# A change to a kernel

A Trainium2 kernel in raw Bass. Each change is traced through the code before it is run; then its result is given, and at the end why.

## The inputs

The reference program's inputs, by name, type and shape:

~~~text
L0_attn_hidden_states: float32 [16, 512, 256]
L0_attn_in_proj_w: float32 [1024, 256]
L0_attn_conv_w: float32 [512, 64, 4]
L0_attn_conv_b: float32 [512]
L0_attn_ln_g: float32 [512]
L0_attn_ln_b: float32 [512]
L0_attn_fc_w: float32 [256, 512]
L0_attn_fc_b: float32 [256]
L0_attn_cproj_w: float32 [512, 256]
L0_attn_cproj_b: float32 [512]
L0_attn_out_w: float32 [256, 512]
L0_ffn_wf: float32 [256, 256]
L0_ffn_uf: float32 [256, 256]
L0_ffn_bf: float32 [256]
L0_ffn_wi: float32 [256, 256]
L0_ffn_ui: float32 [256, 256]
L0_ffn_bi: float32 [256]
L0_ffn_wc: float32 [256, 256]
L0_ffn_uc: float32 [256, 256]
L0_ffn_bc: float32 [256]
L0_ffn_wo: float32 [256, 256]
L0_ffn_uo: float32 [256, 256]
L0_ffn_bo: float32 [256]
L0_ffn_in_c: float32 [256]
L0_c: float32 [16, 256]
L0_wmod: float32 [256, 1536]
L1_attn_w_qkv: float32 [256, 768]
L1_attn_w_out: float32 [256, 256]
L1_attn_head_scales: float32 [16]
L1_attn_head_dirs: float32 [16, 8]
L1_ffn_Wr: float32 [256, 8]
L1_ffn_br: float32 [8]
L1_ffn_W_up: float32 [4, 256, 682]
L1_ffn_b_up: float32 [4, 682]
L1_ffn_W_down: float32 [8, 682, 256]
L1_ffn_b_down: float32 [8, 256]
L1_c: float32 [16, 256]
L1_wmod: float32 [256, 1536]
~~~

## The kernel

This version passes the check below. Parts that the changes do not touch are left out, as marked.

~~~python
from contextlib import ExitStack
import numpy as np
import concourse.bass as bass
from concourse import mybir
F32 = mybir.dt.float32
F32R = mybir.dt.float32r
BF16 = mybir.dt.bfloat16
I32 = mybir.dt.int32
U32 = mybir.dt.uint32
ALU = mybir.AluOpType
ACT = mybir.ActivationFunctionType
AX = mybir.AxisListType
P = 128
NB = 16
T = 512
TT = T // P
D = 256
DK = D // P
NT = NB * TT
INNER = 512
IK = INNER // P
# ... lines 22 to 24 left out
SHIFT_A, SCALE_A, GATE_A, SHIFT_B, SCALE_B, GATE_B = 0, 2, 4, 6, 8, 10
class Signal:
    def __init__(self, ctx, nc, name, per=1, before=0):
        self.sem = ctx.enter_context(nc.semaphore(name))
        self.per, self.before = per, before
    def __call__(self, i, k):
        return self.sem, i * self.per + (self.before + k)
# ... lines 32 to 35 left out
def program(nc, t, out):
    with ExitStack() as outer:
        def keep(name, shape, dt=F32):
            return outer.enter_context(nc.sbuf_tensor(name, shape, dt))
        ps = outer.enter_context(nc.psum_tensor("psum", [P, 8, BANK], F32))
        mem = {
            "x": keep("x_residual", [P, NT, D]),
            "ident": keep("ident", [P, P]),
            "mod0": keep("mod0", [P, 12, NB]),
            "mod1": keep("mod1", [P, 12, NB]),
            "neg_half": keep("neg_half", [P, TT]),
# ... lines 47 to 62 left out
        def sb(name, shape, dt=F32):
            return ctx.enter_context(nc.sbuf_tensor(name, shape, dt))
        def sem(name):
            return ctx.enter_context(nc.semaphore(name))
# ... lines 67 to 70 left out
        mod = [mem["mod0"], mem["mod1"]]
        loaded, consts, silu_done, mod_done, raw, signed = (
            sem(n) for n in ("md_loaded", "md_consts", "md_silu", "md_product", "md_raw", "md_signed"))
        block = ctx.enter_context(nc.Block())
        @block.sync
        def _(sp):
            for l in range(2):
                sp.dma_start(cT[l][:, :, :], t[f"L{l}_cT"].rearrange("(k p) b -> p k b", p=P)).then_inc(loaded, 16)
                sp.dma_start(wmod[l][:, :, :], t[f"L{l}_wmod"].rearrange("(k p) n -> p k n", p=P)).then_inc(loaded, 16)
            sp.dma_start(mem["ident"][:, :], t["ident"]).then_inc(loaded, 16)
            sp.wait_ge(loaded, 5 * 16)
        @block.scalar
        def _(act):
            act.wait_ge(loaded, 5 * 16)
            for l in range(2):
                act.activation(silu_c[l][:, :, :], cT[l][:, :, :], ACT.Silu).then_inc(silu_done, 1)
        @block.tensor
        def _(pe):
            for l in range(2):
                pe.wait_ge(silu_done, l + 1)
                for j in range(12):
                    for k in range(DK):
                        last = pe.matmul(ps[:, l, j * NB:(j + 1) * NB], wmod[l][:, k, j * P:(j + 1) * P],
                                         silu_c[l][:, k, :], start=(k == 0), stop=(k == DK - 1))
                last.then_inc(mod_done, 1)
# ... lines 96 to 120 left out
        def sb(name, shape, dt=F32):
            return ctx.enter_context(nc.sbuf_tensor("mw_" + name, shape, dt))
        def sem(name):
            return ctx.enter_context(nc.semaphore("mw_" + name))
# ... lines 125 to 135 left out
        x_in, big, small = sem("x"), sem("big"), sem("small")
        scaled, consts, folded, hi, comb = (sem(n) for n in ("scaled", "consts", "folded", "hi", "comb"))
        block = ctx.enter_context(nc.Block())
# ... lines 139 to 209 left out
    x, ident, mod = mem["x"], mem["ident"], mem["mod0"]
    with ExitStack() as ctx:
        def sb(name, shape, dt=F32):
            return ctx.enter_context(nc.sbuf_tensor(name, shape, dt))
        def pair(name, shape):
            return sb(name + "_hi", shape, F32R), sb(name + "_lo", shape, F32R)
        def signal(name, per=1, before=0):
            return Signal(ctx, nc, "mx_" + name, per, before)
# ... lines 218 to 226 left out
        ones = sb("ones", [P, P], F32R)
# ... lines 228 to 233 left out
        var_eps = sb("var_eps", [P, TT])
        rstd = sb("rstd", [P, TT])
# ... lines 236 to 239 left out
        gate = sb("gate", [P, IK, T])
# ... lines 241 to 254 left out
        s_stat, s_mom, s_eps = signal("stat", TT), signal("moments", TT), signal("eps")
        s_pow, s_xn = signal("rstd"), signal("xn", TT)
        lnt, hTf, hTh, hTl = signal("ln_turned"), signal("hT_full", DK), signal("hT_hi", DK), signal("hT_lo", DK)
        hp, hh, hl = signal("h_product", IK), signal("h_hi", IK), signal("h_lo", IK)
        gp, gs = signal("gate_product", IK), signal("gate_silu", IK)
# ... lines 260 to 265 left out
        block = ctx.enter_context(nc.Block())
# ... lines 267 to 353 left out
        def _(pe):
            pe_turn_ln(pe, 0)
            pe_h(pe, 0, True)
            body(pe, 0, True, False)
            with pe.Fori(1, NB - 1) as i:
                body(pe, i, False, False)
            body(pe, NB - 1, False, True)
            pe_turn_out(pe, NB - 1)
# ... lines 362 to 454 left out
            pool.tensor_tensor(rstd[:, :], var_eps[:, :], mem["neg_half"][:, :], ALU.pow).then_inc(s_pow.sem, 1)
# ... lines 456 to 463 left out
        def _(pool):
            pool_rstd(pool, 0)
            with pool.Fori(0, NB - 1) as i:
                pool_body(pool, i, False)
            pool_body(pool, NB - 1, True)
# ... lines 469 to 522 left out
        def _(act):
            act_hT(act, 0, True)
            act_h_hi(act, 0, True)
            act_body(act, 0, True, False)
            with act.Fori(1, NB - 1) as i:
                act_body(act, i, False, False)
            act_body(act, NB - 1, False, True)
def recurrent_stage(nc, t, ps, mem):
    x, ident, mod = mem["x"], mem["ident"], mem["mod0"]
    STEPS = NB
    with ExitStack() as ctx:
        def sb(name, shape, dt=F32):
            return ctx.enter_context(nc.sbuf_tensor("rc_" + name, shape, dt))
        def pair(name, shape):
            return sb(name + "_hi", shape, F32R), sb(name + "_lo", shape, F32R)
        def signal(name, per=1, before=0):
            return Signal(ctx, nc, "rc_" + name, per, before)
# ... lines 540 to 545 left out
        def signal(name, per=1, before=0):
            return Signal(ctx, nc, "rc_" + name, per, before)
        with ExitStack() as ctx_w:
# ... lines 549 to 551 left out
            small, hi, lo, start = (ctx_w.enter_context(nc.semaphore("rcw_" + n)) for n in ("small", "hi", "lo", "start"))
            with nc.Block() as block:
                @block.sync
                def _(sp):
                    for n, name in enumerate(names):
                        if n >= len(full):
                            sp.wait_ge(lo, n - len(full) + 1)
                        sp.dma_start(full[n % len(full)][:, :, :],
                                     t[name + "T"].rearrange("(k p) n -> p k n", p=P)).then_inc(loaded[n], 16)
                        if n == 0:
                            for j, b in enumerate(("bf", "bi", "bc", "bo")):
                                sp.dma_start(bias[:, j, :], t[b]).then_inc(small, 16)
                            sp.dma_start(in_c[:, :], t["in_c"]).then_inc(small, 16)
                    sp.wait_ge(small, 5 * 16)
                @block.scalar
                def _(act):
                    for n, name in enumerate(names):
                        act.wait_ge(loaded[n], 16)
                        act.activation(w[name][0][:, :, :], full[n % len(full)][:, :, :], ACT.Copy).then_inc(hi, 1)
                @block.vector
                def _(dve):
                    dve.wait_ge(small, 5 * 16)
                    dve.tensor_copy(c[:, :, :], in_c[:, :].unsqueeze(2).to_broadcast([P, DK, T])).then_inc(start, 1)
                    for n, name in enumerate(names):
                        dve.wait_ge(hi, n + 1)
                        dve.tensor_tensor(w[name][1][:, :, :], full[n % len(full)][:, :, :],
                                          w[name][0][:, :, :].bitcast(F32), ALU.subtract).then_inc(lo, 1)
                    dve.wait_ge(start, 1)
                    dve.wait_ge(lo, len(names))
        with ExitStack() as ctx:
# ... lines 582 to 594 left out
            s_pow, s_xn = sig("rstd"), sig("xn", TT)
            lnt, hTf, hTh, hTl = sig("ln_turned"), sig("hT_full", DK), sig("hT_hi", DK), sig("hT_lo", DK)
            up, ga = sig("gate_product", 3 * DK), sig("gate", 3 * DK)
# ... lines 598 to 695 left out
            def _(dve):
                dve_layer_norm(dve, 0, True)
                dve_c_lo(dve, -1)
                dve_hT_lo(dve, 0)
                dve_layer_norm(dve, 1, False)
                with dve.Fori(0, STEPS - 2) as i:
                    dve_step(dve, i, False)
                    dve_layer_norm(dve, i + 2, False)
                dve_step(dve, STEPS - 2, False)
                dve_step(dve, STEPS - 1, True)
            def pool_rstd(pool, i):
                pool.wait_ge(*s_eps(i, 1))
                pool.tensor_tensor(rstd[:, :], var_eps[:, :], mem["neg_half"][:, :], ALU.pow).then_inc(s_pow.sem, 1)
# ... lines 709 to 714 left out
            def _(pool):
                pool_rstd(pool, 0)
                pool_rstd(pool, 1)
                with pool.Fori(0, STEPS - 2) as i:
                    pool_new(pool, i)
                    pool_rstd(pool, i + 2)
                pool_new(pool, STEPS - 2)
                pool_new(pool, STEPS - 1)
            def act_hT(act, i):
                act.wait_ge(*lnt(i, 1))
                act.nop(nofuse=True)
                for f in range(DK):
                    act.activation(hT[:, f, :], bank(SIDE + f), ACT.Identity,
                                   bias=mod[:, SHIFT_B + f, bass.ds(i, 1)],
                                   scale=mod[:, SCALE_B + f, bass.ds(i, 1)]).then_inc(hTf.sem, 1)
# ... lines 730 to 756 left out
            def _(act):
                act_c_hi(act, -1)
                act_hT(act, 0)
                act_out(act, 0)
                with act.Fori(0, STEPS - 1) as i:
                    act_step(act, i, False)
                act_step(act, STEPS - 1, True)
                act.wait_ge(*cop(0, 1))
                act.activation(out_c[:, :, :], ps[:, SIDE:SIDE + 2, :], ACT.Copy).then_inc(coe.sem, 1)
                act.wait_ge(*coe(0, 1))
        with ExitStack() as ctx:
            z = [sb2(ctx, nc, f"rt_z{n}", [P, DK, T]) for n in range(2)]
            d = [sb2(ctx, nc, f"rt_d{n}", [P, DK, T]) for n in range(2)]
            zs, th, sc, tu, ad = (Signal(ctx, nc, "rt_" + n, 2) for n in ("sum", "tanh", "gated", "turned", "added"))
# ... lines 771 to 790 left out
            def _(act):
                def step(i, u, first):
# ... lines 793 to 798 left out
                    for m in range(DK):
                        last = act.activation(d[u][:, m, :], d[u][:, m, :], ACT.Copy,
                                              scale=mod[:, GATE_B + m, bass.ds(2 * i + u, 1)])
# ... lines 802 to 824 left out
            def _(dve):
                with dve.Fori(0, NB // 2) as i:
                    for u in range(2):
                        dve.wait_ge(*tu(i, u + 1))
                        tiles = x[:, bass.ds((2 * i + u) * TT, TT), :]
                        dve.tensor_tensor(tiles, tiles, ps[:, 2 * u:2 * u + 2, :].rearrange(
                            "p k (a d) -> p (k a) d", a=2), ALU.add).then_inc(ad.sem, 1)
                dve.wait_ge(*ad(NB // 2 - 1, 2))
def sb2(ctx, nc, name, shape, dt=F32):
    return ctx.enter_context(nc.sbuf_tensor(name, shape, dt))
# ... lines 835 to 837 left out
NG = HEADS // GROUP
# ... lines 839 to 842 left out
LOADS = ((0, (0, 3), slice(0, 1)), (0, (3, 5), slice(1, 2)), (0, (5, 6), slice(2, 3)),
         (1, (0, 3), slice(0, 3)), (1, (3, 5), slice(0, 2)), (1, (5, 6), slice(0, 1)))
N_STORES = 2 * 3 * 2
STACK = len(Q_PARTS) * HD
def attention_weights(nc, t, ps, mem, wq, wk, wv, wo, ident_b, mask_q, mask_k):
    with ExitStack() as ctx:
        def sb(name, shape, dt=F32):
            return ctx.enter_context(nc.sbuf_tensor("aw_" + name, shape, dt))
        def sem(name):
            return ctx.enter_context(nc.semaphore("aw_" + name))
# ... lines 853 to 857 left out
        small, big, fold, prod, hi, lo, const = (sem(n) for n in ("small", "big", "fold", "prod", "hi", "lo", "const"))
        block = ctx.enter_context(nc.Block())
        @block.sync
        def _(sp):
            sp.dma_start(dirs[:, :], t["head_dirs"]).then_inc(small, 16)
            sp.dma_start(scales[:, :], t["head_scales"]).then_inc(small, 16)
            sp.dma_start(f_qT[:, :, :], t["wqT"].rearrange("(k p) n -> p k n", p=P)).then_inc(small, 16)
            for n, f in enumerate((f_k, f_v)):
                sp.dma_start(f[:, :, :], t["w_qkv"][:, (n + 1) * D:(n + 2) * D].rearrange(
                    "(k p) n -> p k n", p=P)).then_inc(big, 16)
            sp.dma_start(f_o[:, :, :], t["w_out1"].rearrange("(k p) n -> p k n", p=P)).then_inc(big, 16)
            sp.dma_start(masks[:, :, :], t["masks"].rearrange("n p m -> p n m")).then_inc(big, 16)
# ... lines 870 to 878 left out
                dve.scalar_tensor_tensor(d, mem["ident"][:, :], ATT_SCALE, d, ALU.mult, ALU.add).then_inc(fold, 1)
# ... lines 880 to 882 left out
            dve.tensor_copy(ident_b[:, :], mem["ident"][:, :]).then_inc(const, 1)
# ... lines 884 to 891 left out
        def _(act):
            for n, (f, w) in enumerate(((f_q, wq), (f_k, wk), (f_v, wv), (f_o, wo))):
                if n == 0:
                    act.wait_ge(fold, 5)
                if n == 1:
                    act.wait_ge(big, 64)
                act.activation(w[0][:, :, :], f[:, :, :], ACT.Copy).then_inc(hi, 1)
# ... lines 899 to 911 left out
def attention_stage(nc, t, ps, mem):
    x, ident, mod = mem["x"], mem["ident"], mem["mod1"]
    with ExitStack() as ctx:
        def sb(name, shape, dt=F32):
            return ctx.enter_context(nc.sbuf_tensor("at_" + name, shape, dt))
        def pair(name, shape):
            return sb(name + "_hi", shape, F32R), sb(name + "_lo", shape, F32R)
        def signal(name, per=1, before=0):
            return Signal(ctx, nc, "at_" + name, per, before)
# ... lines 921 to 929 left out
        var_eps, rstd = sb("var_eps", [P, TT]), sb("rstd", [P, TT])
# ... lines 931 to 952 left out
        s_stat, s_mom, s_eps = signal("stat", TT), signal("moments", TT), signal("eps")
        s_pow, s_xn = signal("rstd"), signal("xn", TT)
# ... lines 955 to 957 left out
        stored = signal("stored", 16 * N_STORES)
        loaded = [signal(f"loaded{g}", 16 * len(LOADS)) for g in range(NG)]
# ... lines 960 to 965 left out
        block = ctx.enter_context(nc.Block())
# ... lines 967 to 1163 left out
        def dve_norm(dve, b, first=False):
# ... lines 1165 to 1184 left out
        def dve_neg_max(dve, b, g, first=False):
# ... lines 1186 to 1303 left out
        def act_hT(act, b):
# ... lines 1305 to 1308 left out
            for f in range(DK):
                act.activation(hT[:, f, :], bank((SIDE_A, SIDE_B)[f]), ACT.Identity,
                               bias=mod[:, SHIFT_A + f, bass.ds(b, 1)],
                               scale=mod[:, SCALE_A + f, bass.ds(b, 1)]).then_inc(hTf.sem, 1)
# ... lines 1313 to 1327 left out
        def act_delta(act, b, m):
            act.wait_ge(*wp(b, m + 1))
            act.nop(nofuse=True)
            act.activation(delta[:, m, :], bank((SIDE_A, SIDE_B)[m]), ACT.Copy,
                           scale=mod[:, GATE_A + m, bass.ds(b, 1)]).then_inc(dl.sem, 1)
# ... lines 1333 to 1369 left out
            pool.tensor_tensor(rstd[:, :], var_eps[:, :], mem["neg_half"][:, :], ALU.pow).then_inc(s_pow.sem, 1)
# ... lines 1371 to 1376 left out
        def _(pool):
            pool_rstd(pool, 0)
            pool_rstd(pool, 1)
            pool_qk3(pool, 0)
            with pool.Fori(0, NB - 2) as i:
                pool_qk3(pool, i + 1)
                pool_rstd(pool, i + 2)
            pool_qk3(pool, NB - 1)
        def sp_store(sp, b, side):
            if side == 0 and not (isinstance(b, int) and b == 0):
                sp.wait_ge(*loaded[NG - 1](b - 1, loaded[0].per))
            sp.wait_ge(*q3(b, 2 * side + 2))
            for j in range(3):
                for m in range(2):
                    sp.dma_start(parts_dram[side, j, :, 8 * m:8 * m + 8, :].rearrange("c h t -> h c t"),
                                 qk_parts[side][:, j, m, :]).then_inc(stored.sem, 16)
        def sp_load(sp, b, g):
            if not (isinstance(b, int) and b == 0):
                sp.wait_ge(*stp(b - 1, 3 * GROUP * (g + 1)))
            if g == 0:
                sp.wait_ge(*stored(b, stored.per))
            for side, n, parts in LOADS:
# ... lines 1399 to 1401 left out
                sp.dma_start((q_stack, k_stack)[side][n[0] * HD:n[1] * HD, GROUP * g:GROUP * (g + 1), :], src
                             ).then_inc(loaded[g].sem, 16)
# ... lines 1404 to 1423 left out
        def _(sp):
            sp_store(sp, 0, 0)
            sp_store(sp, 0, 1)
            sp.wait_ge(const.sem, 4)
            for g in range(NG):
                sp_load(sp, 0, g)
            sp_row(sp, 0, 0)
            with sp.Fori(0, NB - 1) as i:
                sp_batch(sp, i, False)
            sp_batch(sp, NB - 1, True)
EXPERTS = 8
CAP = NB * T // EXPERTS
SLOTS = CAP // P
CHUNKS = CAP // T
FF = 682
FK = -(-FF // P)
PER_GROUP = 2
# ... lines 1441 to 1448 stand in the diff
            return ctx.enter_context(nc.sbuf_tensor("ro_" + name, shape, dt))
# ... lines 1450 to 1490 stand in the diff
                last.then_inc(lnt.sem, 1)
            def route(b, u, first):
                pe.wait_ge(*hTf(b, 1))
                for n in range(TT):
                    for k in range(DK):
# ... lines 1496 to 1501 stand in the diff
                    for f in range(DK):
                        last = pe.transpose(ps[:, 4 * u + 2 + n // 2, (n % 2) * D + f * P:(n % 2) * D + (f + 1) * P],
# ... lines 1504 to 1509 stand in the diff
            turn(2, 0, False)
            route(1, 1, True)
            with pe.Fori(1, NB // 2 - 1) as i:
# ... lines 1513 to 1520 left out
        def _(dve):
            def statistics(b, u):
# ... lines 1523 to 1530 left out
                dve.tensor_scalar(var_eps[u][:, :], moments[u][:, :, 1], EPS, None, ALU.add).then_inc(s_eps.sem, 1)
            def norm(b, u, first):
                if not first:
                    dve.wait_ge(*lnt(b - 2, 1))
                dve.wait_ge(*s_pow(b, 1))
                for n in range(TT):
                    tile = x[:, bass.ds(b * TT + n, 1), :].rearrange("p a d -> p (a d)")
                    dve.tensor_scalar(xn[u][:, n, :], tile, moments[u][:, n, 0:1], rstd[u][:, n:n + 1],
                                      ALU.subtract, ALU.mult).then_inc(s_xn.sem, 1)
            def keep_logits(b, u):
                dve.wait_ge(*lgp(b, 1))
# ... lines 1542 to 1548 stand in the diff
            norm(0, 0, True)
            dve.wait_ge(*s_xn(0, TT))
            statistics(2, 0)
            norm(1, 1, True)
            with dve.Fori(0, NB // 2 - 2) as i:
# ... lines 1554 to 1564 left out
                keep_logits(b + u, u)
            for u in range(2):
                keep_logits(b + 2 + u, u)
# ... lines 1568 to 1578 stand in the diff
                act.wait_ge(*lnt(b, 1))
                if not first:
                    act.wait_ge(*bp(b - 2, 1))
                act.nop(nofuse=True)
                for f in range(DK):
                    last = act.activation(hT[u][:, f, :], ps[:, 4 * u + f, :], ACT.Identity,
                                          bias=mod[:, SHIFT_B + f, bass.ds(b, 1)],
# ... lines 1586 to 1594 stand in the diff
            modulate(1, 1, True)
            keep_h(0, 0, True)
            modulate(2, 0, False)
            keep_h(0, 1, True)
            with act.Fori(1, NB // 2 - 1) as i:
                modulate(2 * i + 1, 1, False)
                keep_h(i, 0, False)
                modulate(2 * i + 2, 0, False)
                keep_h(i, 1, False)
# ... lines 1604 to 1610 stand in the diff
            return ctx.enter_context(nc.sbuf_tensor("ch_" + name, shape, dt))
        def sem(name):
            return ctx.enter_context(nc.semaphore("ch_" + name))
        top, total = sb("top", [P, NT]), sb("total", [P, NT])
        prob = sb("prob", [P, NT, EXPERTS])
        by_expert = sb("by_expert", [P, TT, EXPERTS, SEQ])
# ... lines 1617 to 1619 left out
        same, before = sb("same", [P, P]), sb("before", [P, P])
# ... lines 1621 to 1623 left out
        ones = sb("ones", [P, T])
# ... lines 1625 to 1632 left out
        low_b = sb("low_b", [P, TT, EXPERTS, SEQ], BF16)
        p_col = sb("p_col", [P, 1])
        tile_no = sb("tile_no", [P, TT, SEQ])
        one_hot = sb("one_hot", [P, SEQ * EXPERTS * SLOTS])
        facts = sb("facts", [P, TT, SEQ, EXPERTS, 2, SLOTS], BF16)
        match = [sb(f"match{j}", [P, EXPERTS, P], BF16) for j in range(TT)]
        number = sb("number", [P, EXPERTS, SLOTS])
        consts, s, e1, turned, cnt, counted, made, took, done = (sem(n) for n in (
# ... lines 1641 to 1647 stand in the diff
        steps = {}
        @block.sync
        def _(sp):
            for dst, name in ((bits_i, "bits_i"), (bits_f, "bits_f"), (same, "same_expert"), (before, "before"),
# ... lines 1652 to 1663 stand in the diff
            act.activation(prob[:, :, :], prob[:, :, :], ACT.Exp).then_inc(e1, 1)
        @block.vector
        def _(dve):
# ... lines 1667 to 1671 left out
            then(dve.tensor_reduce(top[:, :], logits[:, :, :], AX.X, ALU.max))
            then(dve.tensor_tensor(prob[:, :, :], logits[:, :, :], top[:, :].unsqueeze(2).to_broadcast([P, NT, EXPERTS]),
# ... lines 1674 to 1687 left out
            dve.wait_ge(consts, 16 * n_consts)
# ... lines 1689 to 1692 left out
            with dve.Fori(0, BITS) as i:
                if True:
# ... lines 1695 to 1700 left out
                    dve.tensor_scalar(step[:, :], ps[:, 1, 0:1], float(CAP), bits_f[:, bass.ds(i, 1)], ALU.is_ge,
                                      ALU.mult).then_inc(s, 1)
# ... lines 1703 to 1757 left out
        def _(pe):
# ... lines 1759 to 1763 left out
            pe.wait_ge(consts, 16 * n_consts)
# ... lines 1765 to 1767 left out
            pe.wait_ge(s, steps["counts"])
            pe.matmul(ps[:, 2, 0:1], same[:, :], counts[:, 0:1], start=True, stop=True)
            pe.matmul(ps[:, 3, 0:1], before[:, :], counts[:, 1:2], start=True, stop=True).then_inc(turned, 1)
            pe.wait_ge(s, steps["upto"])
            pe.matmul(ps[:, 4, 0:1], before[:, :], upto[:, T - 1:T], start=True, stop=True).then_inc(turned, 1)
            pe.wait_ge(s, steps["place"])
# ... lines 1774 to 1776 left out
            pe.wait_ge(s, steps["facts"])
            def add_up(c, first, final):
                for j in range(TT):
                    pe.wait_ge(m_sems[j], c + 1)
                    for e in range(EXPERTS):
                        w = 2 * SLOTS
                        rhs = facts[:, j, bass.ds(c, 1), e, :, :].rearrange("p c v a -> p (c v a)")
                        last = pe.matmul(ps[:, 6, e * w:(e + 1) * w], match[j][:, e, :], rhs,
                                         start=(first and j == 0 and e == 0), stop=(final and j == TT - 1),
                                         skip_group_check=True)
                    last.then_inc(u_sems[j], 1)
                if final:
                    pe.wait_ge(u_sems[TT - 1], SEQ)
            add_up(0, True, False)
            with pe.Fori(1, SEQ - 1) as c:
# ... lines 1792 to 1798 stand in the diff
        def sb(name, shape, dt=F32):
            return ctx.enter_context(nc.sbuf_tensor("ex_" + name, shape, dt))
        def pair(name, shape):
            return sb(name + "_hi", shape, F32R), sb(name + "_lo", shape, F32R)
        def signal(name, per=1, before=0):
            return Signal(ctx, nc, "ex_" + name, per, before)
        f_up = sb("f_up", [P, DK, FK * P])
        f_down = [sb(f"f_down{e}", [P, FK, D]) for e in range(PER_GROUP)]
        w_up = pair("w_up", [P, DK, FK * P])
        w_down = [pair(f"w_down{e}", [P, FK, D]) for e in range(PER_GROUP)]
        b_up = sb("b_up", [P, GROUPS, FK])
        b_down = sb("b_down", [P, EXPERTS, D])
        tok = [sb(f"tok{u}", [P, TT, ROW]) for u in range(2)]
        tok_s = pair("tok", [P, DK, T])
        mid = [sb(f"mid{n}", [P, T]) for n in range(3)]
        mid_s = pair("mid", [P, FK, T])
        summed = sb("summed", [P, TT, D])
        result = [sb(f"result{u}", [P, TT, D]) for u in range(2)]
        small = signal("small")
        up_in, dn_in = signal("up_loaded", 16), [signal(f"down_loaded{e}", 16) for e in range(PER_GROUP)]
# ... lines 1819 to 1825 stand in the diff
        def up_bank(f):
            return ps[:, 2 + f % 3, :]
        @block.gpsimd
        def _(pool):
            def gather(n, e, c, u, first):
                if not first:
                    pool.wait_ge(*rs(n - 2, TT))
                    pool.nop(nofuse=True)
                for a in range(TT):
                    pool.indirect_dma_start(
                        out=tok[u][:, a, :], out_offset=None, in_=rows_dram[:, :],
                        in_offset=bass.IndirectOffsetOnAxis(ap=index[:, e, c * TT + a:c * TT + a + 1], axis=0)
                    ).then_inc(gath[u].sem, 16)
            def scatter(n, e, c, u, first):
                pool.wait_ge(*rs(n, TT))
                if not first:
                    pool.wait_ge(*scat(n - 1, 16 * TT))
# ... lines 1843 to 1849 stand in the diff
            gather(*order[0], True)
            gather(*order[1], True)
# ... lines 1852 to 1855 left out
            pool.wait_ge(*scat(len(order) - 1, 16 * TT))
        @block.sync
        def _(sp):
            sp.dma_start(b_up[:, :, :], t["b_up"]).then_inc(small.sem, 16)
            sp.dma_start(b_down[:, :, :], t["b_down"].partition_broadcast(P)).then_inc(small.sem, 16)
            def load(g, first):
                if not first:
                    sp.wait_ge(*ul(g - 1, 1))
                sp.dma_start(f_up[:, :, :], t["w_up"][bass.ds(g, 1), :, :].rearrange("g (k p) n -> p (g k) n", p=P)
                             ).then_inc(up_in.sem, 16)
                for e in range(PER_GROUP):
                    if not first:
                        sp.wait_ge(*dlo(g - 1, e + 1))
                    sp.dma_start(f_down[e][:, :, :], t["w_down"][bass.ds(g * PER_GROUP + e, 1), :, :].rearrange(
                        "g (k p) n -> p (g k) n", p=P)).then_inc(dn_in[e].sem, 16)
# ... lines 1871 to 1874 left out
        def _(pe):
            def turn(n, u, gathers, first):
                pe.wait_ge(gath[u].sem, gathers)
# ... lines 1878 to 1883 left out
            def inner(n, g, first):
                pe.wait_ge(*tl(n, DK))
                pe.wait_ge(*ul(g, 1))
                for f in range(FK):
                    if f >= 3:
                        pe.wait_ge(*si(n, f - 2))
                    elif not first:
                        pe.wait_ge(*si(n - 1, FK - 2 + f))
# ... lines 1892 to 1894 left out
                    last.then_inc(up.sem, 1)
            def outer(n, g, e, first):
                pe.wait_ge(*ml(n, FK))
                pe.wait_ge(*dlo(g, e + 1))
                for a in range(TT):
                    if a % 2 == 0 and not first:
                        pe.wait_ge(*sm(n - 1, a + 2))
# ... lines 1902 to 1905 left out
                    if a % 2:
                        last.then_inc(dp.sem, 1)
# ... lines 1908 to 1920 left out
        def _(dve):
# ... lines 1922 to 1924 left out
                                  ALU.subtract).then_inc(ul.sem, 1)
            def split_down(g, e):
# ... lines 1927 to 1932 stand in the diff
                    dve.tensor_tensor(tok_s[1][:, f, :], ps[:, f, :], tok_s[0][:, f, :].bitcast(F32),
                                      ALU.subtract).then_inc(tl.sem, 1)
            def group(g, first, final):
# ... lines 1936 to 1942 stand in the diff
                        tok_lo(n + 1)
                    for a in range(TT):
                        if a % 2 == 0:
                            dve.wait_ge(*dp(n, a // 2 + 1))
                        if a == 0 and not (first and m == 0):
                            dve.wait_ge(*rs(n - 1, TT))
# ... lines 1949 to 1954 stand in the diff
                    if not final and m == CHUNKS - 1:
                        split_down(g + 1, 0)
            dve.wait_ge(small.sem, 32)
# ... lines 1958 to 1962 left out
            with dve.Fori(1, GROUPS - 1) as g:
# ... lines 1964 to 1966 left out
        def _(act):
            def split_up(g):
                act.wait_ge(*up_in(g, 16))
                act.activation(w_up[0][:, :, :], f_up[:, :, :], ACT.Copy).then_inc(uh.sem, 1)
            def split_down(g, e):
                act.wait_ge(*dn_in[e](g, 16))
                act.activation(w_down[e][0][:, :, :], f_down[e][:, :, :], ACT.Copy).then_inc(dh.sem, 1)
            def tok_hi(n):
                for f in range(DK):
                    act.wait_ge(*tp(n, f + 1))
                    act.activation(tok_s[0][:, f, :], ps[:, f, :], ACT.Copy).then_inc(th.sem, 1)
            def group(g, first, final):
                for m in range(PER_LOOP):
                    n, e = g * PER_LOOP + m, m // CHUNKS
                    for f in range(FK):
                        act.wait_ge(*up(n, f + 1))
                        if f >= 3:
                            act.wait_ge(*ml(n, f - 2))
                        elif not (first and m == 0):
                            act.wait_ge(*ml(n - 1, FK - 2 + f))
                        act.nop(nofuse=True)
                        act.activation(mid[f % 3][:, :], up_bank(f), ACT.Silu,
                                       bias=b_up[:, bass.ds(g, 1), f:f + 1].rearrange("p g f -> p (g f)")
# ... lines 1990 to 2015 stand in the diff
            tok_hi(0)
            group(0, True, False)
# ... lines 2018 to 2115 stand in the diff
        return np.asarray(i[name]).reshape(-1, P).T
    conv_w = np.asarray(i["L0_attn_conv_w"])
    g = conv_w.shape[1]
    blocks = np.zeros((IK * TAPS, P, P), np.float32)
# ... lines 2120 to 2139 left out
    before = same & (row < col_no)
    a = {
# ... lines 2142 to 2153 left out
        "before": before.astype(np.float32), "iota": np.tile(np.arange(P, dtype=np.float32), (P, 1)),
# ... lines 2155 to 2170 left out
~~~

## The check

Each version is built for the chip and then run in the instruction-level simulator with its race detector on. The run must end, and the outputs must be finite and agree with the reference within bounds. A version can fail by a data race, a semaphore race, a deadlock, NaN or inf, wrong values, a read of memory that it has not written, or a refusal by the build. The simulator fills memory that was never written with NaN and refuses most reads of bytes that still belong to an earlier tile. The race detector takes semaphore waits and drains, with what follows from them, as order. Queue order serves between TensorE's matmuls and transposes, except in the row-tile case below; on another engine it does not order a compute instruction's write after an earlier compute instruction's read, whatever the distance. It also counts as data races, when nothing orders them, two engines on one PSUM bank and 32-partition quadrant, reads included; two matmuls from different row tiles of one tiling mode into one bank and quadrant; and two Pool instructions in which different Q7 cores both read or both write the same 16 partitions, the cores being counted from each operand's start partition. A wait on an engine's compute instruction covers its earlier compute instructions. Most reads of SBUF or PSUM bytes last written under another tensor's name are refused, padding included.

## Change 1, to the kernel above

~~~diff
--- before.py
+++ after.py
@@ -1441,8 +1441,8 @@
 GROUPS = EXPERTS // PER_GROUP
 SEQ = NB * T // 512
 BITS = 30
-ROW = D + EXPERTS
-def router_stage(nc, t, ps, mem, rows_dram, y_dram, logits):
+ROW = D + EXPERTS + D
+def router_stage(nc, t, ps, mem, rows_dram, logits):
     x, ident, mod = mem["x"], mem["ident"], mem["mod1"]
     with ExitStack() as ctx:
         def sb(name, shape, dt=F32):
@@ -1450,41 +1450,43 @@
         def signal(name, per=1, before=0):
             return Signal(ctx, nc, "ro_" + name, per, before)
         w_r, b_r = sb("w_r", [P, DK, EXPERTS]), sb("b_r", [P, EXPERTS])
-        zeros = sb("zeros", [P, 8 * D])
+        ones = sb("ones", [P, P])
+        diag = [sb(f"diag{u}", [P, DK, P]) for u in range(2)]
+        gate_row = [sb(f"gate_row{u}", [P, D]) for u in range(2)]
         stats, moments, var_eps, rstd, xn = ([sb(f"{n}{u}", [P, TT] + tail) for u in range(2)] for n, tail in (
             ("stats", [6]), ("moments", [2]), ("var_eps", []), ("rstd", []), ("xn", [D])))
         hT = [sb(f"hT{u}", [P, DK, T]) for u in range(2)]
         h_tok = [sb(f"h_tok{u}", [P, TT, D]) for u in range(2)]
-        small, zeroed, cleared = signal("small"), signal("zeroed"), signal("cleared")
+        small, filled = signal("small"), signal("ones")
         s_stat, s_mom, s_eps = signal("stat", TT), signal("moments", TT), signal("eps")
         s_pow, s_xn = signal("rstd"), signal("xn", TT)
         lnt, hTf, lgp, lgs, bp, be = (signal(n) for n in (
             "ln_turned", "hT", "logit_product", "logits", "turned_back", "h_kept"))
-        stored = [signal(f"stored{u}", 16) for u in range(2)]
+        dg, gp, gk = (signal(n) for n in ("diag", "gate_product", "gate_kept"))
+        stored = [signal(f"stored{u}", 32) for u in range(2)]
         block = ctx.enter_context(nc.Block())
         @block.sync
         def _(sp):
             sp.dma_start(w_r[:, :, :], t["w_r"].rearrange("(k p) n -> p k n", p=P)).then_inc(small.sem, 16)
             sp.dma_start(b_r[:, :], t["b_r"].partition_broadcast(P)).then_inc(small.sem, 16)
-            sp.wait_ge(zeroed.sem, 1)
-            for n in range(8):
-                sp.dma_start(y_dram[n * 8 * P:(n + 1) * 8 * P, :].rearrange("(p a) d -> p (a d)", p=P),
-                             zeros[:, :]).then_inc(cleared.sem, 16)
             with sp.Fori(0, NB // 2) as i:
                 for u in range(2):
                     b = 2 * i + u
                     sp.wait_ge(*be(b, 1))
                     sp.dma_start(rows_dram[bass.ds(b * T, T), 0:D].rearrange("(n p) d -> p n d", p=P),
                                  h_tok[u][:, :, :]).then_inc(stored[u].sem, 16)
+                    sp.wait_ge(*gk(b, 1))
+                    sp.dma_start(rows_dram[bass.ds(b * T, T), D + EXPERTS:ROW].rearrange("(n p) d -> p n d", p=P),
+                                 gate_row[u][:, :].unsqueeze(1).to_broadcast([P, TT, D])).then_inc(stored[u].sem, 16)
             for u in range(2):
-                sp.wait_ge(stored[u].sem, 16 * (NB // 2))
-            sp.wait_ge(cleared.sem, 8 * 16)
+                sp.wait_ge(*stored[u](NB // 2 - 1, 32))
         @block.tensor
         def _(pe):
             def turn(b, u, first):
                 pe.wait_ge(*s_xn(b, TT))
                 if not first:
                     pe.wait_ge(*lgs(b - 2, 1))
+                    pe.wait_ge(*gk(b - 2, 1))
                 for f in range(DK):
                     for n in range(TT):
                         last = pe.transpose(ps[:, 4 * u + f, n * P:(n + 1) * P], xn[u][:, n, f * P:(f + 1) * P], ident[:, :])
@@ -1496,6 +1498,11 @@
                         last = pe.matmul(ps[:, 4 * u, n * EXPERTS:(n + 1) * EXPERTS], hT[u][:, k, n * P:(n + 1) * P],
                                          w_r[:, k, :], start=(k == 0), stop=(k == DK - 1))
                 last.then_inc(lgp.sem, 1)
+                pe.wait_ge(*dg(b, 1))
+                for f in range(DK):
+                    last = pe.matmul(ps[:, 4 * u + 1, f * P:(f + 1) * P], ones[:, :], diag[u][:, f, :],
+                                     start=True, stop=True)
+                last.then_inc(gp.sem, 1)
                 if not first:
                     pe.wait_ge(*be(b - 2, 1))
                 for n in range(TT):
@@ -1504,6 +1511,7 @@
                                             hT[u][:, f, n * P:(n + 1) * P], ident[:, :])
                 last.then_inc(bp.sem, 1)
             pe.wait_ge(small.sem, 32)
+            pe.wait_ge(filled.sem, 1)
             turn(0, 0, True)
             turn(1, 1, True)
             route(0, 0, True)
@@ -1542,7 +1550,6 @@
                 dve.tensor_tensor(logits[:, bass.ds(b * TT, TT), :],
                                   ps[:, 4 * u, 0:TT * EXPERTS].rearrange("p (n e) -> p n e", e=EXPERTS),
                                   b_r[:, :].unsqueeze(1).to_broadcast([P, TT, EXPERTS]), ALU.add).then_inc(lgs.sem, 1)
-            dve.memset(zeros[:, :], 0.0).then_inc(zeroed.sem, 1)
             dve.wait_ge(small.sem, 32)
             statistics(0, 0)
             statistics(1, 1)
@@ -1568,11 +1575,23 @@
             dve.wait_ge(*lgs(NB - 1, 1))
         @block.gpsimd
         def _(pool):
-            with pool.Fori(0, NB // 2) as i:
+            def steps(b, u, first):
+                pool.wait_ge(*s_eps(b, 1))
+                pool.tensor_tensor(rstd[u][:, :], var_eps[u][:, :], mem["neg_half"][:, :], ALU.pow
+                                   ).then_inc(s_pow.sem, 1)
+                if not first:
+                    pool.wait_ge(*gp(b - 2, 1))
+                pool.nop(nofuse=True)
+                for f in range(DK):
+                    last = pool.tensor_tensor(diag[u][:, f, :], ident[:, :],
+                                              mod[:, GATE_B + f, bass.ds(b, 1)].to_broadcast([P, P]), ALU.mult)
+                last.then_inc(dg.sem, 1)
+            pool.memset(ones[:, :], 1.0).then_inc(filled.sem, 1)
+            for u in range(2):
+                steps(u, u, True)
+            with pool.Fori(1, NB // 2) as i:
                 for u in range(2):
-                    pool.wait_ge(*s_eps(2 * i + u, 1))
-                    pool.tensor_tensor(rstd[u][:, :], var_eps[u][:, :], mem["neg_half"][:, :], ALU.pow
-                                       ).then_inc(s_pow.sem, 1)
+                    steps(2 * i + u, u, False)
         @block.scalar
         def _(act):
             def modulate(b, u, first):
@@ -1586,9 +1605,11 @@
                                           scale=mod[:, SCALE_B + f, bass.ds(b, 1)])
                 last.then_inc(hTf.sem, 1)
             def keep_h(i, u, first):
+                act.wait_ge(*gp(2 * i + u, 1))
+                if not first:
+                    act.wait_ge(*stored[u](i - 1, 32))
+                act.activation(gate_row[u][:, :], ps[:, 4 * u + 1, 0:D], ACT.Copy).then_inc(gk.sem, 1)
                 act.wait_ge(*bp(2 * i + u, 1))
-                if not first:
-                    act.wait_ge(*stored[u](i - 1, 16))
                 act.activation(h_tok[u][:, :, :].rearrange("p n d -> p (n d)"),
                                ps[:, 4 * u + 2:4 * u + 4, :].rearrange("p k n -> p (k n)"), ACT.Copy).then_inc(be.sem, 1)
             modulate(0, 0, True)
@@ -1604,7 +1625,7 @@
             modulate(NB - 1, 1, False)
             keep_h(NB // 2 - 1, 0, False)
             keep_h(NB // 2 - 1, 1, False)
-def choose_stage(nc, t, ps, mem, rows_dram, logits, index):
+def choose_stage(nc, t, ps, mem, rows_dram, logits, index, out):
     ident = mem["ident"]
     with ExitStack() as ctx:
         def sb(name, shape, dt=F32):
@@ -1641,7 +1662,7 @@
             "consts", "steps", "exp", "turned", "count", "counted", "made", "took", "done"))
         m_sems = [sem(f"match{j}") for j in range(TT)]
         u_sems = [sem(f"used{j}") for j in range(TT)]
-        stored = sem("stored")
+        stored, sums = sem("stored"), sem("sums_started")
         tested = sem("tested")
         block = ctx.enter_context(nc.Block())
         n_consts = 7
@@ -1652,12 +1673,14 @@
                               (iota_f, "iota"), (p_col, "p_col")):
                 sp.dma_start(dst[:, :], t[name]).then_inc(consts, 16)
             sp.dma_start(tile_no[:, :, :], t["tile_no"]).then_inc(consts, 16)
+            sp.dma_start(out.rearrange("b (n p) d -> p (b n) d", p=P), mem["x"][:, :, :]).then_inc(sums, 16)
             sp.wait_ge(s, 6)
             with nc.allow_non_contiguous_dma(reason="eight probabilities a row"):
                 for n in range(4):
-                    sp.dma_start(rows_dram[n * 2048:(n + 1) * 2048, D:ROW].rearrange("(n p) e -> p n e", p=P),
+                    sp.dma_start(rows_dram[n * 2048:(n + 1) * 2048, D:D + EXPERTS].rearrange("(n p) e -> p n e", p=P),
                                  prob[:, n * 16:(n + 1) * 16, :]).then_inc(stored, 16)
             sp.wait_ge(stored, 64)
+            sp.wait_ge(sums, 16)
         @block.scalar
         def _(act):
             act.wait_ge(s, 2)
@@ -1792,7 +1815,8 @@
                 add_up(c, False, False)
             add_up(SEQ - 1, False, True)
             pe.drain().then_inc(done, 1)
-def expert_stage(nc, t, ps, mem, rows_dram, y_dram, index):
+def expert_stage(nc, t, ps, mem, rows_dram, index, out):
+    rows_out = out.rearrange("b t d -> (b t) d")
     ident = mem["ident"]
     PER_LOOP = PER_GROUP * CHUNKS
     with ExitStack() as ctx:
@@ -1819,7 +1843,8 @@
         uh, ul, dh, dlo = signal("up_hi"), signal("up_lo"), signal("down_hi", PER_GROUP), signal("down_lo", PER_GROUP)
         gath = [signal(f"gathered{u}", 16 * TT) for u in range(2)]
         tp, th, tl = signal("turned", DK), signal("tok_hi", DK), signal("tok_lo", DK)
-        up, si, mh, ml = (signal(n, FK) for n in ("up_product", "silu", "mid_hi", "mid_lo"))
+        up, si, ml = (signal(n, FK) for n in ("up_product", "silu", "mid_lo"))
+        mh, mh_dve = signal("mid_hi", FK // 2), signal("mid_hi_odd", FK // 2)
         dp, sm, rs = signal("down_product", 2), signal("summed", TT), signal("result", TT)
         scat = signal("scattered", 16 * TT)
         block = ctx.enter_context(nc.Block())
@@ -1843,7 +1868,7 @@
                 pool.nop(nofuse=True)
                 for a in range(TT):
                     pool.indirect_dma_start(
-                        out=y_dram[:, :], out_offset=bass.IndirectOffsetOnAxis(
+                        out=rows_out, out_offset=bass.IndirectOffsetOnAxis(
                             ap=index[:, e, c * TT + a:c * TT + a + 1], axis=0),
                         in_=result[u][:, a, :], in_offset=None, compute_op=ALU.add).then_inc(scat.sem, 16)
             order = [(n, n // CHUNKS, n % CHUNKS, n % 2) for n in range(EXPERTS * CHUNKS)]
@@ -1927,6 +1952,8 @@
                 dve.wait_ge(*dh(g, e + 1))
                 dve.tensor_tensor(w_down[e][1][:, :, :], f_down[e][:, :, :], w_down[e][0][:, :, :].bitcast(F32),
                                   ALU.subtract).then_inc(dlo.sem, 1)
+            def prob_ready(g, m):
+                return gath[m % 2].sem, (g * (PER_LOOP // 2) + m // 2 + 1) * (16 * TT)
             def tok_lo(n):
                 for f in range(DK):
                     dve.wait_ge(*th(n, f + 1))
@@ -1936,7 +1963,12 @@
                 for m in range(PER_LOOP):
                     n = g * PER_LOOP + m
                     for f in range(FK):
-                        dve.wait_ge(*mh(n, f + 1))
+                        if f % 2:
+                            dve.wait_ge(*si(n, f + 1))
+                            dve.tensor_copy(mid_s[0][:, f, :], mid[f % 3][:, :]).then_inc(mh_dve.sem, 1)
+                            dve.wait_ge(*mh_dve(n, f // 2 + 1))
+                        else:
+                            dve.wait_ge(*mh(n, f // 2 + 1))
                         dve.tensor_tensor(mid_s[1][:, f, :], mid[f % 3][:, :], mid_s[0][:, f, :].bitcast(F32),
                                           ALU.subtract).then_inc(ml.sem, 1)
                     if not (final and m == PER_LOOP - 1):
@@ -1949,6 +1981,16 @@
                         dve.tensor_tensor(summed[:, a, :], ps[:, 6 + a // 2, (a % 2) * D:(a % 2 + 1) * D],
                                           b_down[:, bass.ds(g * PER_GROUP + m // CHUNKS, 1), :].rearrange(
                                               "p e d -> p (e d)"), ALU.add).then_inc(sm.sem, 1)
+                    dve.wait_ge(*prob_ready(g, m))
+                    if not (first and m < 2):
+                        dve.wait_ge(*scat(n - 2, 16 * TT))
+                    for a in range(TT):
+                        dve.wait_ge(*sm(n, a + 1))
+                        dve.nop(nofuse=True)
+                        dve.scalar_tensor_tensor(result[m % 2][:, a, :], summed[:, a, :],
+                                                 tok[m % 2][:, a, bass.ds(g * PER_GROUP + (D + m // CHUNKS), 1)],
+                                                 tok[m % 2][:, a, D + EXPERTS:ROW], ALU.mult, ALU.mult
+                                                 ).then_inc(rs.sem, 1)
                     if not final and m == PER_LOOP - 1:
                         split_up(g + 1)
                         split_down(g + 1, 1)
@@ -1990,26 +2032,16 @@
                                        ).then_inc(si.sem, 1)
                         if f == 0 and not (first and m == 0):
                             act.wait_ge(*dp(n - 1, 2))
-                        act.wait_ge(*si(n, f + 1))
-                        act.activation(mid_s[0][:, f, :], mid[f % 3][:, :], ACT.Copy).then_inc(mh.sem, 1)
+                        if f % 2 == 0:
+                            act.wait_ge(*si(n, f + 1))
+                            act.activation(mid_s[0][:, f, :], mid[f % 3][:, :], ACT.Copy).then_inc(mh.sem, 1)
                     if not (final and m == PER_LOOP - 1):
                         tok_hi(n + 1)
-                    for a in range(TT):
-                        act.wait_ge(*sm(n, a + 1))
-                        if a == 0 and not (first and m < 2):
-                            act.wait_ge(*scat(n - 2, 16 * TT))
-                        if a == 0 and m == 0 and not first:
-                            act.wait_ge(*prob_ready(g, m))
-                        act.nop(nofuse=True)
-                        act.activation(result[m % 2][:, a, :], summed[:, a, :], ACT.Copy,
-                                       scale=tok[m % 2][:, a, bass.ds(g * PER_GROUP + (D + e), 1)]).then_inc(rs.sem, 1)
                     if not final and m == PER_LOOP - 1:
                         split_up(g + 1)
                         split_down(g + 1, 1)
                     if not final and m == CHUNKS - 1:
                         split_down(g + 1, 0)
-            def prob_ready(g, m):
-                return gath[m % 2].sem, (g * (PER_LOOP // 2) + m // 2 + 1) * (16 * TT)
             split_up(0)
             split_down(0, 0)
             split_down(0, 1)
@@ -2018,98 +2050,15 @@
             with act.Fori(1, GROUPS - 1) as g:
                 group(g, False, False)
             group(GROUPS - 1, False, True)
-def combine_stage(nc, t, ps, mem, y_dram, out):
-    x, ident, mod = mem["x"], mem["ident"], mem["mod1"]
-    with ExitStack() as ctx:
-        def sb(name, shape, dt=F32):
-            return ctx.enter_context(nc.sbuf_tensor("co_" + name, shape, dt))
-        def signal(name, per=1, before=0):
-            return Signal(ctx, nc, "co_" + name, per, before)
-        BUFS = 2
-        y = [sb(f"y{u}", [P, TT, D]) for u in range(BUFS)]
-        ones = sb("ones", [P, P])
-        diag = [sb(f"diag{u}", [P, DK, P]) for u in range(BUFS)]
-        consts = signal("consts")
-        loaded = [signal(f"loaded{u}", 16) for u in range(BUFS)]
-        dg, bc, sc, ad = (signal(n) for n in ("diag", "gate", "scaled", "added"))
-        stored = [signal(f"stored{u}", 16) for u in range(BUFS)]
-        block = ctx.enter_context(nc.Block())
-        @block.sync
-        def _(sp):
-            def load(b, i, u, first):
-                if not first:
-                    sp.wait_ge(*stored[u](i - 1, 16))
-                sp.dma_start(y[u][:, :, :], y_dram[bass.ds(b * T, T), :].rearrange("(n p) d -> p n d", p=P)
-                             ).then_inc(loaded[u].sem, 16)
-            load(0, 0, 0, True)
-            load(1, 0, 1, True)
-            with sp.Fori(1, NB // 2) as i:
-                for u in range(BUFS):
-                    load(2 * i + u, i, u, False)
-        @block.scalar
-        def _(act):
-            with act.Fori(0, NB // 2) as i:
-                for u in range(BUFS):
-                    b = 2 * i + u
-                    act.wait_ge(*ad(b, 1))
-                    act.dma_start(out[bass.ds(b, 1), :, :].rearrange("b (n p) d -> p (b n) d", p=P),
-                                  y[u][:, :, :]).then_inc(stored[u].sem, 16)
-            for u in range(BUFS):
-                act.wait_ge(stored[u].sem, 16 * (NB // BUFS))
-        @block.gpsimd
-        def _(pool):
-            pool.memset(ones[:, :], 1.0).then_inc(consts.sem, 1)
-            def make(b, u, first):
-                if not first:
-                    pool.wait_ge(*bc(b - 2, 1))
-                    pool.nop(nofuse=True)
-                for f in range(DK):
-                    last = pool.tensor_tensor(diag[u][:, f, :], ident[:, :],
-                                              mod[:, GATE_B + f, bass.ds(b, 1)].to_broadcast([P, P]), ALU.mult)
-                last.then_inc(dg.sem, 1)
-            make(0, 0, True)
-            make(1, 1, True)
-            with pool.Fori(1, NB // 2) as i:
-                for u in range(BUFS):
-                    make(2 * i + u, u, False)
-        @block.tensor
-        def _(pe):
-            def spread(b, u, first):
-                pe.wait_ge(*dg(b, 1))
-                if not first:
-                    pe.wait_ge(*sc(b - 2, 1))
-                for f in range(DK):
-                    last = pe.matmul(ps[:, u, f * P:(f + 1) * P], ones[:, :], diag[u][:, f, :], start=True, stop=True)
-                last.then_inc(bc.sem, 1)
-            pe.wait_ge(consts.sem, 1)
-            spread(0, 0, True)
-            spread(1, 1, True)
-            with pe.Fori(1, NB // 2) as i:
-                for u in range(BUFS):
-                    spread(2 * i + u, u, False)
-        @block.vector
-        def _(dve):
-            with dve.Fori(0, NB // 2) as i:
-                for u in range(BUFS):
-                    b = 2 * i + u
-                    dve.wait_ge(*loaded[u](i, 16))
-                    dve.wait_ge(*bc(b, 1))
-                    dve.tensor_tensor(y[u][:, :, :], y[u][:, :, :],
-                                      ps[:, u, 0:D].unsqueeze(1).to_broadcast([P, TT, D]), ALU.mult).then_inc(sc.sem, 1)
-                    dve.wait_ge(*sc(b, 1))
-                    dve.tensor_tensor(y[u][:, :, :], y[u][:, :, :], x[:, bass.ds(b * TT, TT), :], ALU.add
-                                      ).then_inc(ad.sem, 1)
 def moe_stage(nc, t, ps, mem, out):
     rows_dram = nc.dram_tensor("token_rows", (NB * T, ROW), F32, kind="Internal").ap()
-    y_dram = nc.dram_tensor("moe_sums", (NB * T, D), F32, kind="Internal").ap()
     with ExitStack() as ctx:
         index = ctx.enter_context(nc.sbuf_tensor("slot_tokens", [P, EXPERTS, SLOTS], I32))
         with ExitStack() as ctx_l:
             logits = ctx_l.enter_context(nc.sbuf_tensor("logits", [P, NT, EXPERTS], F32))
-            router_stage(nc, t, ps, mem, rows_dram, y_dram, logits)
-            choose_stage(nc, t, ps, mem, rows_dram, logits, index)
-        expert_stage(nc, t, ps, mem, rows_dram, y_dram, index)
-        combine_stage(nc, t, ps, mem, y_dram, out)
+            router_stage(nc, t, ps, mem, rows_dram, logits)
+            choose_stage(nc, t, ps, mem, rows_dram, logits, index, out)
+        expert_stage(nc, t, ps, mem, rows_dram, index, out)
 def _layout(i):
     c = np.ascontiguousarray
     def col(name):
~~~

### Trace

1. Hunks in order.
- ROW goes from 264 to 520 and `router_stage` loses y_dram.
- Router tensors: `zeros` goes; `ones`, `diag`, `gate_row` come; semaphores dg, gp, gk come; `stored` gets per=32.
- SP adds a gate-row DMA. PE adds a gate product into bank 4u+1. Pool `steps` makes diag. ACT `keep_h` copies the gate row.
- Choose: SP stores x to `out` (`sums`); the probability columns become D:D+EXPERTS.
- Expert: scatter adds into `rows_out`; mh splits into mh and mh_dve; the odd hi copies and the results move from ACT to DVE.
- combine_stage and y_dram go.

2. Router bank 4u+1. `turn` writes it, `modulate` reads it, and `pe.wait_ge(*hTf(b, 1))` precedes the gate product. ACT reads it after `gp(2 * i + u, 1)`. The next transpose there follows `pe.wait_ge(*gk(b - 2, 1))`. DVE reads only bank 4u, and PE turns back into 4u+2 and 4u+3. The two start=True matmuls use disjoint columns and neither accumulates, so a clear of bits costs nothing.

3. Can the router stall? Pool posts s_pow(2), then waits gp(0). PE reaches gp(0) in `route(0, 0, True)`, before `turn(2, 0, False)`. Pool posts s_pow(3), then waits gp(1); `route(1, 1, True)` comes before the loop. For turn(2), gk(0) needs only gp(0) from ACT's first keep_h. Each wait is met by an earlier item.

4. The diag rewrite follows `gp(b - 2, 1)`; dg on the second Pool op covers the first. All operands start at partition 0, so each Q7 core stays on its own partitions. `ones` is covered by `filled`.

5. stored[u] gains 32 a trip. Trip i waits (i-1)*32+32 before writing gate_row, and h_tok follows on the same ACT. Trip i's DMAs need gk and be, which come after that wait, so no other increment can meet it. The final value is 7*32+32 = 256 for eight trips. The stride-0 source is a repeated read, which the Trainium skill's DMA page allows for a source.

6. Row coverage: 0:256 from h_tok, 256:264 from prob, 264:520 from gate_row. A gather of 520 columns meets no unwritten byte.

7. `out` base: SP writes x and waits `sums` at 16 before the stage ends. Scatter n waits scat(n-1), so read-modify-writes of different scatters do not overlap. The value becomes x plus the sum of summed*prob*gate, equal to the removed x + gate*y. The end wait is scat of the last scatter.

8. Expert space: tok grows by 8192 bytes. Printed expert tensors total 131,424 bytes and printed persistent ones about 67,900, near 199,300 of about 212,800. Kept tensors on lines 47 to 62 are not printed.

9. mid path, FK = 6: ACT posts mh for f=0,2,4, DVE posts mh_dve for f=1,3,5; the waits are n*3+1, 2, 3. DVE waits si(n, f+1) for odd f. ACT at f=3 needs ml(n,1), which needs mh for f=0, already issued. DVE writes the odd mid_s[0] after its own earlier dp(n-1,2) wait. No cycle and no stale read.

10. DVE results: PER_LOOP = 4, and prob_ready gives (2g + m//2 + 1)*64, matching n//2+1 gathers on buffer m%2. Gather n+2 waits rs(n), so the count is exact. summed is gated by sm, result by scat(n-2), and summed's reuse by rs(n-1, TT). scalar_tensor_tensor takes SBUF operands from partition 0 and a [P, 1] scalar, legal on VectorE.

11. Waits removed from ACT with the result block: `act.wait_ge(*sm(n, a + 1))` for a=0..3, the scat wait and prob_ready. sm(n,4) had told ACT that PE's outer(n) was finished. Which later ACT writes leaned on it? `split_up(g + 1)` rewrites w_up[0], but ACT has waited up(n, 6), the last product of inner(n), so that one is covered.

12. `split_down(g + 1, 0)` at m = 1 and `split_down(g + 1, 1)` at m = 3 rewrite `w_down[e][0]`. That is the stationary or moving data of outer(n) with e = m // CHUNKS, so at m=1 outer(n) still uses w_down[0], and at m=3 w_down[1]. ACT's remaining waits in trip n are up(n,·), ml(n,·), dp(n-1,2), si, and tp(n+1,·) in tok_hi. The dp wait names n-1, not n.

13. Does the load gate it? ACT's split_down waits `dn_in[e](g, 16)`. SP's load(g+1) waits `ul(g, 1)` and `dlo(g, e + 1)`, both posted by DVE before the products of group g that use these weights. f_down for g+1 can therefore have landed long before outer(n) runs. The DVE half is safe, since DVE has waited dp(n,2) before its own split.

14. Could tp(n+1) order it? Only if PE issues outer(n) before turn(n+1). PE's main order is on lines 1908 to 1920, left out. The printed consumers put the turn first: DVE runs `tok_lo(n + 1)` before `dve.wait_ge(*dp(n, a // 2 + 1))`, and ACT ran `tok_hi(n + 1)` before the sm(n) waits. That fits inner(n), turn(n+1), outer(n).

15. With that order, group 0, m=1: ACT posts its last mid copy, waits tp(2,2), then writes w_down[0][0] once dn_in[0] reaches 32. PE at that point may still wait ml(1,6) for outer(1), or be reading w_down[0][0] in it. No printed wait leads from outer(1) to this write. It is a write after read across engines with nothing between.

16. Weighing: router, choose, the scatter base and the DVE results close. The one open place is ACT's rewrite of w_down[e][0], whose order after outer(n) came from the removed sm(n) waits. The hidden PE order could still close it, but the printed order of its consumers points the other way. The forecast is a data race in the expert stage, first at m = 1 of group 0.

Verdict before the run: it fails with a data race (chance of passing: 35 in 100).

### Result

The version failed with a data race.

~~~text
RaceCondition: Single-core race (core 0)
WRITE(ex_w_down0_hi) without proper synchronization with prior op READ(ex_w_down0_hi) which is PE instruction #12582, but this WRITE is only synchronized with PE instructions through #12579.
Prior Instruction I-8661 :  PE Matmult out=[dt.float32@psum_set+3072:[[4096, 128], [1, 256]]] in=[dt.float32r@ex_w_down0_hi_set:[[1536, 128], [1, 256]], dt.float32r@ex_mid_lo_set:[[3072, 128], [1, 128]]] start_tensor_calc=False stop_tensor_calc=False tile_size=(128, 128) tile_position=(0, 0) 
Current Instruction I-11039 : ACT Activation wait:S[ex_down_loaded0]>=32 out=[dt.float32r@ex_w_down0_hi_set:[[1536, 128], [1, 1536]]] in=[dt.float32@ex_f_down0_set:[[1536, 128], [1, 1536]], 0, 1, 0] func=ActivationFunctionType.Copy  update:S[ex_down_hi]++1
~~~

## Trying a fix

Steps 12 and 15 found it. PE's matmul I-8661 reads `ex_w_down0_hi` in `outer`; ACT's I-11039, waiting only `ex_down_loaded0` at 32, overwrites it. ACT needs `dp(n, 2)` before both rewrites, m = 1 and m = 3, as the old `sm` waits gave.

~~~diff
--- before.py
+++ after.py
@@ -2038,4 +2038,6 @@
                     if not (final and m == PER_LOOP - 1):
                         tok_hi(n + 1)
+                    if not final and m % CHUNKS == CHUNKS - 1:
+                        act.wait_ge(*dp(n, 2))
                     if not final and m == PER_LOOP - 1:
                         split_up(g + 1)
~~~

`dp(n, 2)` is posted by the last product of outer(n), so it covers every PE read of the weights that ACT rewrites at m = 1 and m = 3. The wait is weaker than the removed `sm(n, 4)` wait at the same place, so it should add no cycle. Later `dp` increments follow the counted ones on PE. The remaining risk is a fault that the race hid, likely small since the other paths close in the trace. Chance of passing: 88 in 100.

The patched version passed the check.

The run passed with the wait at m = 1 and m = 3; the report named only `ex_w_down0_hi`, the rewrite at m = 1, and the need at m = 3 follows from the same code. The patched version was not run on a chip. It cures the fault, since both rewrites of `w_down[e][0]` now follow the reads, and keeps the whole change. At m = 3 it also holds back `split_up(g + 1)`, which `up(n, 6)` already covers, so that overlap is given up. The pass came for all hunks together; none is proven alone.

## Why change 1 failed

The rule that decides the case is the check's: a write after another engine's read needs an order after that read, from semaphore waits or drains and what follows from them. Before the change, `act.wait_ge(*sm(n, a + 1))` gave one, because DVE posts `sm` only after its `dp` waits, and `sm(n, 4)` therefore followed all of `outer(n)`. The Trainium skill's architecture overview says that engines run independently and that unsynchronised access to the same memory is a real hazard, so on a chip the matmuls can read wrong weights when the ACT copy overtakes them. No chip run shows it.

The trace in hindsight. The forecast of a data race was right, and for the right cause. Steps 11, 12 and 15 decided it; the wait at 32 on `ex_down_loaded0` fits group 0, m = 1, as step 15 had it.

One list is false by omission. Step 12, "ACT's remaining waits in trip n are up(n,·), ml(n,·), dp(n-1,2), si, and tp(n+1,·)", leaves out `ml(n - 1, FK - 2 + f)` for f = 0, 1, 2; those waits do not order `outer(n)`.

Step 14 inferred the PE order from its consumers, since the PE loop is left out. The message shows that ACT's waits do not cover this read in `outer`. The recounts hold: 131,424 bytes, 8192 bytes, 256, and `prob_ready`. The trace named no second fault, and the patched version showed none.

To carry over. When work that moves to another engine takes its semaphore waits along, list every later access on the old engine and find what now orders each write after the last use of those bytes, and each read after the write that it needs. Check that a remaining wait covers the trip that uses the bytes last: here that is n, and `dp(n - 1, 2)` does not cover it.
